# A change to a kernel

A Trainium2 kernel in raw Bass. Each change is traced through the code before it is run; then its result is given, and at the end why.

## The inputs

The reference program's inputs, by name, type and shape:

~~~text
x: float32 [16, 256, 256]
ctx_1024: float32 [16, 256, 256]
L0_xattn_Wq: float32 [256, 256]
L0_xattn_bq: float32 [256]
L0_xattn_Wk: float32 [256, 256]
L0_xattn_bk: float32 [256]
L0_xattn_Wv: float32 [256, 256]
L0_xattn_bv: float32 [256]
L0_xattn_Wo: float32 [256, 256]
L0_xattn_bo: float32 [256]
L0_ffn_w_gate: float32 [704, 256]
L0_ffn_w_up: float32 [704, 256]
L0_ffn_w_down: float32 [256, 704]
L1_ffn_router_weight: float32 [256, 8]
L1_ffn_w1: float32 [8, 256, 704]
L1_ffn_w2: float32 [8, 352, 256]
~~~

## The kernel

This version passes the check below. Parts that the changes do not touch are left out, as marked.

~~~python
from contextlib import ExitStack
import numpy as np
import concourse.bass as bass
from concourse import mybir
F32 = mybir.dt.float32
BF16 = mybir.dt.bfloat16
I32 = mybir.dt.int32
ALU = mybir.AluOpType
ACT = mybir.ActivationFunctionType
X = mybir.AxisListType.X
P = 128
B, S, D = 16, 256, 256
CH = D // P
TT = S // P
NT = B * TT
FF = 704
HALF = FF // 2
FCH = -(-FF // P)
BLK = 16
TOP_LAGS = 5
HEADS, HD = 16, 16
WINDOW = 128
EXPERTS, EF = 8, 352
# ... lines 24 to 26 left out
ROUND_HALF = 1.5 * 2.0 ** 22
ROUND_INT = 1.5 * 2.0 ** 23
EXPONENT = 0x7F800000
TIES_DOWN = 1.0 - 2.0 ** -22
JOBS = 71
ROWS = EXPERTS * NT + EXPERTS
WIDE = D + EXPERTS
LINE = 16
class Consts:
    pass
def layer_norm_scales(nc, dve, var, std_ready, std_value, std, rstd):
# ... lines 38 to 76 stand in the diff
    def psum(name, shape, dt=F32):
        return ctx.enter_context(nc.psum_tensor(name, shape, dt))
# ... lines 79 to 85 stand in the diff
        cols = sb("cols", [P, 3, CH])
        borow = sb("borow", [1, D])
# ... lines 88 to 98 stand in the diff
            def _(sp):
                for j, m in enumerate(("Wq", "Wk", "Wv", "Wo")):
                    sp.dma_start(mats[:, j], w[m].rearrange("(c p) i -> p c i", p=P)).then_inc(loaded, 16)
                for j, m in enumerate(("bq", "bk", "bv")):
                    for c in range(CH):
                        sp.dma_start(cols[:, j, c:c + 1], w[m].rearrange("(c p a) -> c p a", p=P, a=1)[c]).then_inc(loaded, 16)
                sp.dma_start(borow[:], w["bo"].rearrange("(a d) -> a d", a=1)).then_inc(loaded, 16)
                full = (FCH - 1) * P
                for j, m in enumerate(("gate", "up")):
                    sp.dma_start(k.gu[:, j, 0:FCH - 1], w[m][0:full].rearrange("(c p) i -> p c i", p=P)).then_inc(k.ffn_loaded, 16)
                    sp.dma_start(k.gu[0:FF - full, j, FCH - 1], w[m][full:FF]).then_inc(k.ffn_loaded, 16)
                sp.dma_start(k.dn[:], w["down"].rearrange("(c p) f -> p c f", p=P)).then_inc(k.ffn_loaded, 16)
            @block.gpsimd
            def _(pool):
# ... lines 113 to 117 left out
                nc.gpsimd.affine_select(out=k.upper[:], in_=k.ones[:], compare_op=ALU.is_gt, fill=0.0, base=0,
                                        pattern=[[1, P]], channel_multiplier=-1).then_inc(ids, 1)
                nc.gpsimd.affine_select(out=k.maskf[:, 0], in_=k.zeros[:], compare_op=ALU.is_ge, fill=-BIG, base=0,
                                        pattern=[[-1, P]], channel_multiplier=1).then_inc(ids, 1)
                nc.gpsimd.affine_select(out=k.maskf[:, 1], in_=k.zeros[:], compare_op=ALU.is_ge, fill=-BIG, base=0,
                                        pattern=[[1, P]], channel_multiplier=-1).then_inc(ids, 1)
                nc.gpsimd.affine_select(out=k.onecol[:], in_=k.zeros[:, 0:2 * B - 1], compare_op=ALU.not_equal, fill=1.0,
                                        base=-(B - 1), pattern=[[1, 2 * B - 1]], channel_multiplier=0).then_inc(ids, 1)
# ... lines 126 to 133 stand in the diff
                                        channel_multiplier=0).then_inc(ids, 1)
                nc.gpsimd.memset(k.count[:], 0.0)
                pool.drain()
                nc.gpsimd.iota(k.count[0:1, 4], [[B * S, EXPERTS]], base=0, channel_multiplier=0,
                               allow_small_or_imprecise_dtypes=True).then_inc(ids, 1)
                nc.gpsimd.iota(k.bases[:], [[B * S, EXPERTS]], base=0, channel_multiplier=0,
                               allow_small_or_imprecise_dtypes=True).then_inc(ids, 1)
# ... lines 141 to 155 stand in the diff
                dve.wait_ge(loaded, 16 * NLOAD)
                dve.wait_ge(ids, 9)
# ... lines 158 to 208 left out
def stage_correlate(nc, k, x, ctx_in, ctx_heads, lag_rows, ctx_vo, k_parts):
    with ExitStack() as ctx:
        sb, psum, sem = allocators(nc, ctx)
        xt = sb("a_x", [P, 2, TT, D])
        ct = sb("a_ctx", [P, 2, TT, D])
# ... lines 214 to 222 left out
        y = sb("a_y", [P, 2, S + P])
        vo = sb("a_vo", [P, 2, TT, D])
# ... lines 225 to 230 stand in the diff
        ps_y = psum("a_ps_y", [P, 512])
        ps_v = psum("a_ps_v", [P, TT, D])
# ... lines 233 to 243 stand in the diff
        def steps(eng, step):
            with eng.Fori(0, B // 2 - 1) as i:
# ... lines 246 to 249 left out
        ahead = lambda n, d: not isinstance(n, int) or n + d < B
        load = lambda eng, sems, i, p: eng.wait_ge(sems[p % 2], (i + p // 2) * 16 + 16)
# ... lines 252 to 300 stand in the diff
                    act.wait_ge(ld_k[p], i * 16 + 16)
                    after(act, st_k[p], i * 16)
                    nc.scalar.activation(kp[:, p, 0], ck[:, p], ACT.Copy).then_inc(k_hi, 1)
                def key_middle(n, p):
                    act.wait_ge(k_rest, n + 3)
                    nc.scalar.activation(kp[:, p, 1], ckres[:, p], ACT.Copy).then_inc(k_mid, 1)
# ... lines 307 to 332 left out
            def _(dve):
# ... lines 334 to 341 left out
                def normed(n, p):
                    layer_norm_scales(nc, dve, moments, std_ready, n + 1, std[:], rstd[:])
                    after(dve, xT_done, n - 1)
                    for t in range(TT):
# ... lines 346 to 351 stand in the diff
                    dve.wait_ge(g_done, n + 1)
                    dve.wait_ge(y_done, n + 1)
                    for c in range(CH):
                        m = nc.vector.tensor_scalar(g[:, c], ps_g[:, c], k.kbias[:, c:c + 1], None, ALU.add)
# ... lines 356 to 367 stand in the diff
                dve.sem_inc(xn_ready, 2)
                dve.sem_inc(g_out, 1)
                dve.sem_inc(y_out, 1)
                dve.sem_inc(v_out, 1)
# ... lines 372 to 377 stand in the diff
            def _(pe):
                def transposes(i, p, n):
                    load(pe, ld_c, i, p)
# ... lines 381 to 391 left out
                def step(i, p, n):
# ... lines 393 to 413 left out
                    m.then_inc(y_done, 1)
                pe.sem_inc(cT_done, 2)
# ... lines 416 to 425 stand in the diff
        where = sb("l_where", [1, 8], mybir.dt.uint32)
        wheref = sb("l_wheref", [1, 8])
        lag = sb("l_lag", [1, S])
        hit = sb("l_hit", [1, TOP_LAGS, S])
        sel = sb("l_sel", [1, S])
# ... lines 431 to 434 left out
        inv = sb("l_inv", [B, 1])
        e = sb("l_e", [B, S])
        twice = sb("l_twice", [B, 2, S])
# ... lines 438 to 490 stand in the diff
                nc.vector.tensor_scalar(allmean[:], ps_a[:, 0:S], 1.0 / B, None, ALU.mult)
                dve.drain()
# ... lines 493 to 517 left out
def quant_head(nc, dve, src, groups, amax, scale, inv, val, unit):
    n = src.shape[0]
    nc.vector.tensor_reduce(amax, src, X, ALU.max, apply_absolute_value=True)
# ... lines 521 to 525 left out
    nc.vector.scalar_tensor_tensor(out=val, in0=src, scalar=TIES_DOWN, in1=inv.unsqueeze(2).to_broadcast([n, groups, BLK]),
                                   op0=ALU.mult, op1=ALU.mult)
    dve.drain()
# ... lines 529 to 541 stand in the diff
        rstd = sb("b_rstd", [P, 2, TT])
        shift = sb("b_shift", [P, 2, TT])
# ... lines 544 to 558 left out
        ps_h = psum("f_ps_h", [P, 4, 512])
        ps_t = psum("f_ps_t", [P, 2, 4, P])
        ps_d = psum("f_ps_d", [P, 512])
# ... lines 562 to 576 stand in the diff
        xr = lambda n: k.xr[:, bass.ds(n * TT, TT)]
        row = lambda m: k.xr[:, bass.ds(m, 1)].rearrange("p t d -> p (t d)")
# ... lines 579 to 588 left out
        with nc.Block() as block:
            @block.sync
# ... lines 591 to 605 stand in the diff
                    pool.wait_ge(var_ready, n + 1)
                    after(pool, xn_ready, n - 1)
                    pool.sem_inc(k.taken, 1)
# ... lines 609 to 627 left out
                def step(n, i, p):
# ... lines 629 to 632 left out
                    if has(n + 3, B):
# ... lines 634 to 653 stand in the diff
                    for t in range(TT):
                        m = nc.scalar.activation(xn[:, p, t], row(n * TT + t), ACT.Identity, bias=shift[:, p, t:t + 1],
                                                 scale=rstd[:, p, t:t + 1])
                    m.then_inc(xn_ready, 1)
# ... lines 658 to 670 left out
                def step(n, i, p):
# ... lines 672 to 679 left out
                    if has(2 * n + 4, NT):
# ... lines 681 to 687 stand in the diff
                def add(n, i, p):
                    dve.wait_ge(ld[p % 2], (i + p // 2) * 48 + 48)
                    dve.wait_ge(mix_done, n + 1)
                    nc.vector.tensor_tensor(xr(n), ps_o, xt[:, p % 2], ALU.add).then_inc(x1_ready, 1)
# ... lines 692 to 750 left out
            def _(pe):
                def mixed(n, i, p):
                    pe.wait_ge(ld[p % 2], (i + p // 2) * 48 + 48)
                    after(pe, qT_ready, n - 1)
                    after(pe, x1_ready, n)
                    for t in range(TT):
                        for r in range(TT):
# ... lines 758 to 777 stand in the diff
                    for t in range(TT):
                        for c in range(CH):
                            m = nc.tensor.transpose(ps_x[:, t, c], xq[:, t, c * P:(c + 1) * P], k.ident[:])
# ... lines 781 to 800 left out
                def down(m):
# ... lines 802 to 807 left out
                def step(n, i, p):
                    if has(2 * n, NT):
                        h_turn(2 * n, 0)
                    if has(2 * n + 3, NT):
# ... lines 812 to 819 stand in the diff
                        x_turn(n + 2)
# ... lines 821 to 827 left out
def after(eng, sem, value):
    if not isinstance(value, int) or value > 0:
        eng.wait_ge(sem, value)
def stage_window_attention(nc, k, ctx_in, k_parts, q_parts, w1, w2, router, x3n, table, out):
# ... lines 832 to 841 left out
    with ExitStack() as ctx:
        sb, psum, sem = allocators(nc, ctx)
# ... lines 844 to 878 left out
        ps_m = psum("c_ps_m", [P, 2, 512])
# ... lines 880 to 899 left out
        taken = k.taken
        seen = k.seen
# ... lines 902 to 978 left out
        with nc.Block() as block:
            @block.sync
            def _(sp):
                sp.dma_start(cv[:], tok(ctx_in, 0)).then_inc(ld_cv, 16)
                sp.dma_start(wr[:], router.rearrange("(c p) e -> p c e", p=P)).then_inc(wr_loaded, 16)
                for n in range(2):
                    for half in range(2):
                        sp_stack_k(sp, n, n, half)
                for n in range(2):
                    sp_store_q(sp, n)
                    for half in range(2):
                        sp_stack_q(sp, n, n, half)
                sp_load_values(sp, 1)
                steps(sp, lambda *a: sp_step(sp, *a))
                sp_store_x3n(sp, B - 2, 0)
                sp_store_prob(sp, B // 2 - 2, B // 2 - 1, 0, 2 * TT)
                sp_store_x3(sp, B - 1)
                sp_store_x3n(sp, B - 1, 1)
                sp_store_prob(sp, B // 2 - 1, B // 2, 0, TT)
                sp_store_prob(sp, B // 2 - 1, B // 2 + 1, TT, 2 * TT)
                sp.wait_ge(out_stored, 16 * B)
                for p in range(2):
                    sp.wait_ge(x3_stored[p], 16 * (B // 2))
                sp.wait_ge(p_stored, 16 * (B // 2 + 1))
# ... lines 1003 to 1058 left out
            def _(pool):
# ... lines 1060 to 1075 left out
                def step(n, i, p):
                    for g in range(G):
# ... lines 1078 to 1090 left out
                        if p == 1 and earlier(n, 5):
# ... lines 1092 to 1094 left out
                                pool_scatter(pool, g // 5, i - 1)
                            if not has(n + 1) and g in (3, 6):
                                pool_scatter(pool, TT + g // 5, i - 1)
                        if p == 0 and earlier(n, 6) and g in (4, 7):
                            pool_scatter(pool, TT + g // 5, i - 2)
                pool.wait_ge(k.blanked, 16 * 6)
                steps(pool, step)
                last = B // 2 - 1
                pool_count(pool, last - 1, last, last - 1, 0, 2 * TT)
                pool_slots(pool, last - 1, last, (last - 1) * (4 * TT * 16), 0, 2 * TT)
                pool_scatter(pool, 0, last)
# ... lines 1106 to 1540 left out
        sb, psum, sem = allocators(nc, ctx)
        xb = sb("e_x", [P, 2, WIDE])
        gate = sb("e_gate", [P, 2])
# ... lines 1544 to 1550 left out
        ps_h = psum("e_ps_h", [P, 2, 2, 512])
# ... lines 1552 to 1554 left out
        ld = [sem("e_ld0"), sem("e_ld1")]
# ... lines 1556 to 1558 left out
        (tx_done, tx_out, h_done, silu_done, g_ready, tg_done, tg_out, y_done, y_out) = (
            sem("e_" + n) for n in ("tx_done", "tx_out", "h_done", "silu", "g", "tg_done", "tg_out", "y_done", "y_out"))
# ... lines 1561 to 1570 left out
            def _(sp):
                for p in range(2):
                    sp.sem_inc(listed[p], 16)
                with sp.Fori(0, (JOBS + 1) // 2) as i:
                    for p in range(2):
                        n = i * 2 + p
                        first = sp.value_load(k.job_row[0:1, bass.ds(n, 1)], min_val=0, max_val=(ROWS - 1) * P)
                        sp.wait_ge(listed[p], i * 16 + 16)
                        sp.sem_inc(k.seen, 1)
                        sp.dma_start(k.tokens[:, bass.ds(n, 1)].rearrange("p j o -> p (j o)"), table[bass.ds(first, P)]).then_inc(listed[p], 16)
                for p in range(2):
                    sp.wait_ge(listed[p], 16 * ((JOBS + 1) // 2) + 16)
            @block.gpsimd
            def _(pool):
                def gather(i, p, n):
                    pool.wait_ge(idx_ready, n + 1)
                    pool.sem_inc(k.taken, 1)
                    pool.indirect_dma_start(xb[:, p], None, x3n, bass.IndirectOffsetOnAxis(ap=idx[:, p:p + 1], axis=0)).then_inc(ld[p], 16)
                def scatter(i, p, n):
                    pool.wait_ge(y_out, n + 1)
                    pool.sem_inc(k.taken, 1)
                    pool.indirect_dma_start(out, bass.IndirectOffsetOnAxis(ap=row[:, p:p + 1], axis=0), yt[:, p], None,
                                            compute_op=ALU.add).then_inc(added[p], 16)
                for n in range(5):
                    gather(n // 2, n % 2, n)
                gather(0, 1, 5)
                scatter(0, 0, 0)
                with pool.Fori(0, (JOBS - 7) // 2) as i:
                    for p in range(2):
                        gather(i, p, i * 2 + 6 + p)
                        scatter(i, 1 - p, i * 2 + 1 + p)
                gather(0, 0, JOBS - 1)
                for n in range(JOBS - 6, JOBS):
                    scatter(n // 2, n % 2, n)
                for p in range(2):
                    pool.wait_ge(added[p], 16 * ((JOBS + 1 - p) // 2))
                    pool.sem_inc(k.taken, 1)
            @block.scalar
            def _(act):
                def x_out(n, p):
                    act.wait_ge(tx_done, n + 1)
                    nc.scalar.activation(xT[:, p], ps_x[:], ACT.Copy).then_inc(tx_out, 1)
                def g_out(n):
                    act.wait_ge(tg_done, n + 1)
                    after(act, y_done, n)
                    nc.scalar.activation(gT[:, 0:ECH - 1], ps_g[:, 0:ECH - 1], ACT.Copy)
                    r = EF - (ECH - 1) * P
                    nc.scalar.activation(gT[0:r, ECH - 1], ps_g[0:r, ECH - 1], ACT.Copy).then_inc(tg_out, 1)
                def silu(n, p):
                    act.wait_ge(h_done, n + 1)
                    after(act, g_ready, n)
                    nc.scalar.activation(sg[:], ps_h[:, p, 0, 0:EF], ACT.Silu).then_inc(silu_done, 1)
                x_out(0, 0)
                x_out(1, 1)
                silu(0, 0)
                silu(1, 1)
                x_out(2, 0)
                def step(n, i, p):
                    g_out(n - 1)
                    if not isinstance(n, int) or n < JOBS - 1:
                        silu(n + 1, 1 - p)
                    if not isinstance(n, int) or n < JOBS - 2:
                        x_out(n + 2, p)
                steps(act, step)
                g_out(JOBS - 1)
# ... lines 1636 to 1738 left out
def xattn_ffn(nc, x, ctx_in, ctx_heads, Wq, bq, Wk, bk, Wv, bv, Wo, bo, w_gate, w_up, w_down, router, w1, w2, out):
    scratch = lambda name, shape, dt=F32: nc.dram_tensor(name, shape, dt, kind="Internal").ap()
    lag_rows = scratch("lag_rows", (B, P, S + P))
    ctx_vo = scratch("ctx_vo", (B, S, D))
    mix_rows = scratch("mix_rows", (B, 2 * S))
    k_parts = scratch("k_parts", (3, B * HD, HEADS * S), BF16)
    x3n = scratch("x3n", (B * S + P, WIDE))
    table = scratch("table", (ROWS * P, LINE), I32)
    with ExitStack() as ctx:
        sb, psum, sem = allocators(nc, ctx)
        k = Consts()
        k.ident = sb("ident", [P, P])
        k.identb = sb("identb", [P, P], BF16)
        k.ones = sb("ones", [P, P])
# ... lines 1753 to 1756 left out
        k.onecol = sb("onecol", [P, 2 * B - 1])
# ... lines 1758 to 1772 left out
        k.blanked = sem("blanked")
        setup = sem("setup")
        k.seen, k.taken = sem("sp_seen"), sem("pool_taken")
        with nc.Block() as block:
            @block.vector
            def _(dve):
                nc.vector.memset(k.neghalf[:], -0.5).then_inc(setup, 1)
                nc.vector.memset(k.eps[:], EPS).then_inc(setup, 1)
        with ExitStack() as layer0:
            sb0, _, _ = allocators(nc, layer0)
# ... lines 1783 to 1787 left out
            k.ov = sb0("ov", [P, CH, D])
            k.obias = sb0("obias", [P, D])
# ... lines 1790 to 1803 stand in the diff
        k.w_loaded = sem("w_experts")
        stage_window_attention(nc, k, ctx_in, k_parts, q_parts, w1, w2, router, x3n, table, out)
# ... lines 1806 to 1809 left out
def kernel(**inputs):
# ... lines 1811 to 1816 left out
    for name in _INS:
        a = _np.ascontiguousarray(inputs[name])
        arrays[f"in_{name}_dram"] = a
        args.append(nc.dram_tensor(f"in_{name}_dram", a.shape, _mybir.dt.from_np(a.dtype), kind="ExternalInput").ap())
    by_head = _np.ascontiguousarray(_np.asarray(inputs['ctx_1024']).reshape(B, S, HEADS, HD).transpose(0, 3, 2, 1)).reshape(B * HD, HEADS * S)
    arrays["in_ctx_heads_dram"] = by_head
    args.insert(2, nc.dram_tensor("in_ctx_heads_dram", by_head.shape, _mybir.dt.from_np(by_head.dtype), kind="ExternalInput").ap())
# ... lines 1824 to 1827 left out
~~~

## The check

Each version is built for the chip and then run in the instruction-level simulator with its race detector on. The run must end, and the outputs must be finite and agree with the reference within bounds. A version can fail by a data race, a semaphore race, a deadlock, NaN or inf, wrong values, a read of memory that it has not written, or a refusal by the build. The simulator fills memory that was never written with NaN and refuses most reads of bytes that still belong to an earlier tile.

## Change 1, to the kernel above

~~~diff
--- before.py
+++ after.py
@@ -38,39 +38,6 @@
     dve.wait_ge(std_ready, std_value)
     nc.vector.reciprocal(rstd, std)
     dve.drain()
-def fp4_stretch(nc, dve, src, groups, w, meanwhile=None):
-    n = src.shape[0]
-    amax, scale, inv, val, unit, tmp = (a[:n] for a in w)
-    amax, scale, inv = amax[:, 0:groups], scale[:, 0:groups], inv[:, 0:groups]
-    val, unit, tmp = val[:, 0:groups], unit[:, 0:groups], tmp[:, 0:groups]
-    wide = lambda a: a.unsqueeze(2).to_broadcast([n, groups, BLK])
-    nc.vector.tensor_reduce(amax, src, X, ALU.max, apply_absolute_value=True)
-    if meanwhile:
-        meanwhile()
-    dve.drain()
-    nc.vector.tensor_scalar(scale, amax, 1.0 / 6.0, 1e-12, ALU.mult, ALU.max)
-    dve.drain()
-    nc.vector.reciprocal(inv, scale)
-    dve.drain()
-    nc.vector.tensor_scalar(inv, inv, TIES_DOWN, None, ALU.mult)
-    dve.drain()
-    nc.vector.tensor_tensor(val, src, wide(inv), ALU.mult)
-    dve.drain()
-    nc.vector.tensor_scalar(unit.bitcast(I32), val.bitcast(I32), EXPONENT, None, ALU.bitwise_and)
-    dve.drain()
-    nc.vector.tensor_scalar(unit, unit, 1.0, ROUND_HALF, ALU.max, ALU.mult)
-    dve.drain()
-    return nc.vector.tensor_tensor(tmp, val, unit, ALU.add)
-def fp4_settle(engine, seq, out, groups, work):
-    n = out.shape[0]
-    scale, val, unit, tmp = (work[j][:n][:, 0:groups] for j in (1, 3, 4, 5))
-    engine.tensor_tensor(val, tmp, unit, ALU.subtract)
-    seq.drain()
-    return engine.tensor_tensor(out, val, scale.unsqueeze(2).to_broadcast([n, groups, BLK]), ALU.mult)
-def fp4_work(sb, name, groups):
-    return [sb(f"{name}_amax", [P, groups]), sb(f"{name}_scale", [P, groups]), sb(f"{name}_inv", [P, groups]),
-            sb(f"{name}_val", [P, groups, BLK]), sb(f"{name}_unit", [P, groups, BLK]),
-            sb(f"{name}_tmp", [P, groups, BLK])]
 def allocators(nc, ctx):
     def sb(name, shape, dt=F32):
         return ctx.enter_context(nc.sbuf_tensor(name, shape, dt))
@@ -79,7 +46,7 @@
     def sem(name):
         return ctx.enter_context(nc.semaphore(name))
     return sb, psum, sem
-def stage_weights(nc, k, w, x3n, table, out):
+def stage_weights(nc, k, w):
     with ExitStack() as ctx:
         sb, psum, sem = allocators(nc, ctx)
         mats = sb("mats", [P, 4, CH, D])
@@ -88,11 +55,9 @@
         woT = sb("woT", [P, CH, D])
         bvw = sb("bvw", [P, CH, P])
         bqbk = sb("bqbk", [P, CH])
-        unused = sb("unused", [P, ROWS // 4, LINE], I32)
-        blank = sb("blank", [P, WIDE])
         ps = psum("ps_w", [P, 8, 512])
-        loaded, ids, pe_done, evac, wide_ready, blanks = (
-            sem(n) for n in ("w_loaded", "ids", "w_pe", "w_evac", "w_wide", "w_blanks"))
+        loaded, ids, pe_done, evac, wide_ready = (
+            sem(n) for n in ("w_loaded", "ids", "w_pe", "w_evac", "w_wide"))
         NLOAD = 4 + 3 * CH + 1
         with nc.Block() as block:
             @block.sync
@@ -126,8 +91,6 @@
                 pool.wait_ge(ids, 7)
                 nc.gpsimd.tensor_copy(k.identb[:], k.ident[:]).then_inc(ids, 1)
                 nc.gpsimd.tensor_copy(k.mask[:], k.maskf[:]).then_inc(ids, 1)
-                nc.gpsimd.iota(unused[:], [[0, ROWS // 4], [0, LINE]], base=B * S, channel_multiplier=1).then_inc(blanks, 1)
-                nc.gpsimd.memset(blank[:], 0.0).then_inc(blanks, 1)
                 nc.gpsimd.iota(k.numbers[:], [[P, NT], [0, LINE]], base=0, channel_multiplier=1).then_inc(ids, 1)
                 nc.gpsimd.affine_select(out=k.earlier[:], in_=k.ones[:, 0:EXPERTS * EXPERTS].rearrange("p (e f) -> p e f", e=EXPERTS),
                                         compare_op=ALU.is_gt, fill=0.0, base=0, pattern=[[1, EXPERTS], [-1, EXPERTS]],
@@ -141,15 +104,6 @@
                 nc.gpsimd.iota(k.job[:], [[1, JOBS + 1]], base=0, channel_multiplier=0,
                                allow_small_or_imprecise_dtypes=True).then_inc(ids, 1)
                 pool.wait_ge(ids, 14)
-            @block.scalar
-            def _(act):
-                act.wait_ge(blanks, 2)
-                for q in range(4):
-                    rows = table[q * (ROWS // 4) * P:(q + 1) * (ROWS // 4) * P]
-                    act.dma_start(rows.rearrange("(a p) o -> p a o", p=P), unused[:]).then_inc(k.blanked, 16)
-                act.dma_start(x3n[B * S:B * S + P], blank[:]).then_inc(k.blanked, 16)
-                act.dma_start(out[B * S:B * S + P], blank[:, 0:D]).then_inc(k.blanked, 16)
-                act.wait_ge(k.blanked, 16 * 6)
             @block.vector
             def _(dve):
                 nc.vector.memset(k.gu[FF - (FCH - 1) * P:, :, FCH - 1], 0.0)
@@ -225,6 +179,13 @@
         ck = sb("a_ck", [P, 2, TT, S])
         ckres = sb("a_ckres", [P, 2, TT, S])
         kp = sb("a_kp", [P, 2, 3, TT, S], BF16)
+        GU, DN = 2 * FCH * D // BLK // (B // 2), CH * FF // BLK // (B // 2)
+        w_amax, w_scale, w_inv = (sb("a_w_" + n, [P, GU + DN]) for n in ("amax", "scale", "inv"))
+        w_val, w_unit, w_tmp = (sb("a_w_" + n, [P, GU + DN, BLK]) for n in ("val", "unit", "tmp"))
+        gu_groups = k.gu[:].rearrange("p j c (g k) -> p (j c g) k", k=BLK)
+        dn_groups = k.dn[:].rearrange("p c (g k) -> p (c g) k", k=BLK)
+        def weight_parts(i):
+            return ((gu_groups[:, bass.ds(i * GU, GU)], slice(0, GU)), (dn_groups[:, bass.ds(i * DN, DN)], slice(GU, GU + DN)))
         ps_x = psum("a_ps_x", [P, CH, S])
         ps_c = psum("a_ps_c", [P, CH, S])
         ps_g = psum("a_ps_g", [P, CH, S])
@@ -233,11 +194,13 @@
         ld_x = [sem("a_ldx0"), sem("a_ldx1")]
         ld_c = [sem("a_ldc0"), sem("a_ldc1")]
         (var_ready, std_ready, xn_ready, xT_done, xT_out, cT_done, cT_out, g_done, g_out,
-         y_done, y_out, v_done, v_out, stored) = (sem("a_" + n) for n in (
+         y_done, y_out, v_done, v_out) = (sem("a_" + n) for n in (
              "var", "std", "xn", "xT_done", "xT_out", "cT_done", "cT_out", "g_done", "g_out",
-             "y_done", "y_out", "v_done", "v_out", "stored"))
+             "y_done", "y_out", "v_done", "v_out"))
+        w_scaled, w_stretched = sem("a_w_scaled"), sem("a_w_stretched")
         taken = k.taken
-        st_dma = [sem("a_st0"), sem("a_st1")]
+        st_y = [sem("a_sty0"), sem("a_sty1")]
+        st_v = [sem("a_stv0"), sem("a_stv1")]
         ld_k = [sem("a_ldk0"), sem("a_ldk1")]
         st_k = [sem("a_stk0"), sem("a_stk1")]
         k_hi, k_rest, k_mid, k_low = (sem("a_" + n) for n in ("k_hi", "k_rest", "k_mid", "k_low"))
@@ -252,49 +215,76 @@
         with nc.Block() as block:
             @block.sync
             def _(sp):
-                with sp.Fori(0, B // 2) as i:
+                def load_in(n, i, p):
+                    sp.wait_ge(xn_ready, n + 1)
+                    sp.dma_start(xt[:, p], x[bass.ds(n, 1)].rearrange("b (t p) d -> p (b t) d", p=P)).then_inc(ld_x[p], 16)
+                    sp.wait_ge(cT_done, n + 1)
+                    sp.dma_start(ct[:, p], ctx_in[bass.ds(n, 1)].rearrange("b (t p) d -> p (b t) d", p=P)).then_inc(ld_c[p], 16)
+                    sp.wait_ge(k_rest, n + 1)
+                    sp.sem_inc(k.seen, 1)
+                    sp.dma_start(ck[:, p].rearrange("p h t -> p (h t)"),
+                                 ctx_heads[p * P:(p + 1) * P, bass.ds(i * (TT * S), TT * S)]).then_inc(ld_k[p], 16)
+                def store_keys(n, i, p):
+                    sp.wait_ge(k_low, n + 1)
+                    sp.sem_inc(k.seen, 1)
+                    sp.dma_start(k_parts[:, p * P:(p + 1) * P, bass.ds(i * (TT * S), TT * S)].rearrange("s e c -> e s c"),
+                                 kp[:, p].rearrange("p s h t -> p s (h t)")).then_inc(st_k[p], 16)
+                def store_out(n, i, p):
+                    sp.wait_ge(y_out, n + 2)
+                    sp.sem_inc(k.seen, 1)
+                    sp.dma_start(lag_rows[bass.ds(n, 1)].rearrange("b p j -> p (b j)"), y[:, p]).then_inc(st_y[p], 16)
+                    sp.wait_ge(v_out, n + 2)
+                    sp.sem_inc(k.seen, 1)
+                    sp.dma_start(ctx_vo[bass.ds(n, 1)].rearrange("b (t p) d -> p (b t) d", p=P), vo[:, p]).then_inc(st_v[p], 16)
+                def skewed(n, i, p):
+                    sp.wait_ge(st_y[p], i * 16 + 16)
+                    sp.sem_inc(k.seen, 1)
+                    sp.dma_start(k.rows[:, bass.ds(n, 1)].rearrange("p b s -> p (b s)"),
+                                 bass.AP(tensor=lag_rows.tensor, offset=n * (P * (S + P)), ap=[[S + P + 1, P], [1, S]])).then_inc(k.rows_in, 16)
+                for n in range(4):
+                    load_in(n, n // 2, n % 2)
+                    if n == 3:
+                        store_keys(0, 0, 0)
+                        store_out(0, 0, 0)
+                with sp.Fori(0, B // 2 - 2) as i:
                     for p in range(2):
-                        n = i * 2 + p
-                        sp.wait_ge(xn_ready, n + 1)
-                        sp.dma_start(xt[:, p], x[bass.ds(n, 1)].rearrange("b (t p) d -> p (b t) d", p=P)).then_inc(ld_x[p], 16)
-                        sp.wait_ge(cT_done, n + 1)
-                        sp.dma_start(ct[:, p], ctx_in[bass.ds(n, 1)].rearrange("b (t p) d -> p (b t) d", p=P)).then_inc(ld_c[p], 16)
-                        sp.wait_ge(k_rest, n + 1)
-                        sp.sem_inc(k.seen, 1)
-                        sp.dma_start(ck[:, p].rearrange("p h t -> p (h t)"),
-                                     ctx_heads[p * P:(p + 1) * P, bass.ds(i * (TT * S), TT * S)]).then_inc(ld_k[p], 16)
+                        load_in(i * 2 + 4 + p, i + 2, p)
+                        store_keys(i * 2 + 1 + p, i + p, 1 - p)
+                        store_out(i * 2 + 1 + p, i + p, 1 - p)
+                        skewed(i * 2 + p, i, p)
+                for n in range(B - 3, B):
+                    store_keys(n, n // 2, n % 2)
+                    store_out(n, n // 2, n % 2)
+                    skewed(n - 1, (n - 1) // 2, (n - 1) % 2)
+                skewed(B - 1, B // 2 - 1, 1)
+                for p in range(2):
+                    sp.wait_ge(st_v[p], 16 * (B // 2))
+                    sp.wait_ge(st_k[p], 16 * (B // 2))
             @block.gpsimd
             def _(pool):
                 def rest(n, p):
                     pool.wait_ge(k_hi, n + 1)
                     pool.sem_inc(taken, 1)
                     nc.gpsimd.tensor_tensor(ckres[:, p], ck[:, p], kp[:, p, 0], ALU.subtract).then_inc(k_rest, 1)
-                def low(i, n, p):
+                def low(n, p):
                     pool.wait_ge(k_mid, n + 1)
                     pool.sem_inc(taken, 1)
                     nc.gpsimd.tensor_tensor(kp[:, p, 2], ckres[:, p], kp[:, p, 1], ALU.subtract).then_inc(k_low, 1)
-                    pool.wait_ge(k_low, n + 1)
+                def settle_weights(i):
+                    pool.wait_ge(w_stretched, i + 1)
                     pool.sem_inc(taken, 1)
-                    pool.dma_start(k_parts[:, p * P:(p + 1) * P, bass.ds(i * (TT * S), TT * S)].rearrange("s e c -> e s c"),
-                                   kp[:, p].rearrange("p s h t -> p s (h t)")).then_inc(st_k[p], 16)
+                    nc.gpsimd.tensor_tensor(w_val[:], w_tmp[:], w_unit[:], ALU.subtract)
+                    pool.drain()
+                    for part, at in weight_parts(i):
+                        m = nc.gpsimd.tensor_tensor(part, w_val[:, at], w_scale[:, at].unsqueeze(2).to_broadcast([P, at.stop - at.start, BLK]),
+                                                    ALU.mult)
+                    m.then_inc(k.w_settled, 1)
                 pool.sem_inc(k_rest, 2)
-                pool.sem_inc(stored, 2)
                 with pool.Fori(0, B // 2) as i:
                     for p in range(2):
-                        n = i * 2 + p
-                        rest(n, p)
-                        pool.wait_ge(y_out, n + 2)
-                        pool.sem_inc(taken, 1)
-                        pool.dma_start(lag_rows[bass.ds(n, 1)].rearrange("b p j -> p (b j)"), y[:, p]).then_inc(st_dma[p], 16)
-                        pool.wait_ge(v_out, n + 2)
-                        pool.sem_inc(taken, 1)
-                        pool.dma_start(ctx_vo[bass.ds(n, 1)].rearrange("b (t p) d -> p (b t) d", p=P), vo[:, p]).then_inc(st_dma[p], 16)
-                        low(i, n, p)
-                        pool.wait_ge(st_dma[p], i * 32 + 32)
-                        pool.sem_inc(stored, 1)
-                for p in range(2):
-                    pool.wait_ge(st_k[p], 16 * (B // 2))
-                    pool.sem_inc(taken, 1)
+                        rest(i * 2 + p, p)
+                        low(i * 2 + p, p)
+                    settle_weights(i)
             @block.scalar
             def _(act):
                 def key_high(n, i, p):
@@ -346,6 +336,27 @@
                         m = nc.vector.tensor_scalar(xn[:, p, t], xt[:, p, t], moments[:, t, 0:1], rstd[:, t:t + 1],
                                                     ALU.subtract, ALU.mult)
                     m.then_inc(xn_ready, 1)
+                def scale_weights(i):
+                    after(dve, k.w_settled, i)
+                    dve.sem_inc(w_scaled, 1)
+                    for part, at in weight_parts(i):
+                        nc.vector.tensor_reduce(w_amax[:, at], part, X, ALU.max, apply_absolute_value=True)
+                    dve.drain()
+                    nc.vector.tensor_scalar(w_scale[:], w_amax[:], 1.0 / 6.0, 1e-12, ALU.mult, ALU.max)
+                    dve.drain()
+                    nc.vector.reciprocal(w_inv[:], w_scale[:])
+                    dve.drain()
+                    nc.vector.tensor_scalar(w_inv[:], w_inv[:], TIES_DOWN, None, ALU.mult)
+                    dve.drain()
+                    for part, at in weight_parts(i):
+                        nc.vector.tensor_tensor(w_val[:, at], part, w_inv[:, at].unsqueeze(2).to_broadcast([P, at.stop - at.start, BLK]),
+                                                ALU.mult)
+                def stretch_weights():
+                    nc.vector.tensor_scalar(w_unit[:].bitcast(I32), w_val[:].bitcast(I32), EXPONENT, None, ALU.bitwise_and)
+                    dve.drain()
+                    nc.vector.tensor_scalar(w_unit[:], w_unit[:], 1.0, ROUND_HALF, ALU.max, ALU.mult)
+                    dve.drain()
+                    nc.vector.tensor_tensor(w_tmp[:], w_val[:], w_unit[:], ALU.add).then_inc(w_stretched, 1)
                 def step(i, p, n):
                     dve.wait_ge(xT_out, n + 1)
                     nc.vector.tensor_reduce(k.xsum[:, :, bass.ds(n, 1)], xnT[:, p], X, ALU.add)
@@ -356,12 +367,19 @@
                     m.then_inc(g_out, 1)
                     if ahead(n, 2):
                         variance(i, p + 2, n + 2)
-                    dve.wait_ge(stored, n + 1)
+                    if p == 0:
+                        scale_weights(i)
+                    else:
+                        stretch_weights()
+                    after(dve, st_y[p], i * 16)
+                    dve.sem_inc(w_scaled, 1)
                     dve.wait_ge(y_done, n + 2)
                     nc.vector.tensor_copy(y[:, p, 0:S], ps_y[:, 0:S])
                     nc.vector.tensor_copy(y[:, p, S:S + P], ps_y[:, 0:P]).then_inc(y_out, 1)
                     if ahead(n, 2):
                         normed(n + 2, p)
+                    after(dve, st_v[p], i * 16)
+                    dve.sem_inc(w_scaled, 1)
                     dve.wait_ge(v_done, n + 1)
                     nc.vector.tensor_tensor(vo[:, p], ps_v[:], k.obias[:].unsqueeze(1).to_broadcast([P, TT, D]),
                                             ALU.add).then_inc(v_out, 1)
@@ -372,6 +390,7 @@
                 for n in range(2):
                     variance(0, n, n)
                     normed(n, n)
+                dve.wait_ge(k.ffn_loaded, 16 * 5)
                 steps(dve, step)
                 dve.drain()
             @block.tensor
@@ -416,10 +435,10 @@
                 pe.sem_inc(y_done, 1)
                 transposes(0, 0, 0)
                 steps(pe, step)
-def stage_lags(nc, k, lag_rows, mix_rows):
+def stage_lags(nc, k, x, ctx_vo, mix_rows):
     with ExitStack() as ctx:
         sb, psum, sem = allocators(nc, ctx)
-        rows = sb("l_rows", [P, B, S])
+        rows = k.rows
         mean = sb("l_mean", [B, S])
         allmean = sb("l_all", [1, S])
         top = sb("l_top", [1, 8])
@@ -438,53 +457,74 @@
         ps_m = psum("l_ps_m", [B, 512])
         ps_a = psum("l_ps_a", [1, 512])
         ps_b = psum("l_ps_b", [B, 512])
-        loaded, lag_ready, pe_done, mean_ready, sel_ready, z_ready, e_ready, w_ready, stored, stretched, settled = (
-            sem("l_" + n) for n in ("loaded", "lag", "pe", "mean", "sel", "z", "e", "w", "stored", "stretched", "settled"))
-        work = [fp4_work(sb, f"l4{p}", FCH * D // BLK) for p in range(2)]
-        matrices = [(k.gu[:, j].rearrange("p c (g k) -> p (c g) k", k=BLK), FCH * D // BLK) for j in range(2)]
-        matrices.append((k.dn[:].rearrange("p c (g k) -> p (c g) k", k=BLK), CH * FF // BLK))
+        ps_w = psum("l_ps_w", [P, 2, 1024])
+        lag_ready, pe_done, mean_ready, sel_ready, z_ready, e_ready, w_ready, stored, w_turned, w_out = (
+            sem("l_" + n) for n in ("lag", "pe", "mean", "sel", "z", "e", "w", "stored", "w_turned", "w_out"))
+        CHUNKS = 3 * CH
         with nc.Block() as block:
             @block.sync
             def _(sp):
-                skew = bass.AP(tensor=lag_rows.tensor, offset=0, ap=[[S + P + 1, P], [P * (S + P), B], [1, S]])
-                sp.dma_start(rows[:], skew).then_inc(loaded, 16)
+                for n in range(2):
+                    load_mixed(sp, k, x, ctx_vo, n, n)
                 sp.wait_ge(w_ready, 1)
                 sp.dma_start(mix_rows.rearrange("b (r u) -> b r u", r=2), twice[:]).then_inc(stored, 16)
                 sp.wait_ge(stored, 16)
+                for n in range(2):
+                    load_weights(sp, k, mix_rows, n, n)
             @block.gpsimd
             def _(pool):
                 nc.gpsimd.iota(lag[:], [[1, S]], base=0, channel_multiplier=0,
                                allow_small_or_imprecise_dtypes=True).then_inc(lag_ready, 1)
-                for j, (m, groups) in enumerate(matrices):
-                    pool.wait_ge(stretched, j + 1)
-                    pool.sem_inc(k.taken, 1)
-                    fp4_settle(nc.gpsimd, pool, m, groups, work[j % 2]).then_inc(settled, 1)
-                pool.wait_ge(settled, len(matrices))
             @block.tensor
             def _(pe):
-                pe.wait_ge(loaded, 16)
+                def turn_weights(first, end):
+                    for r in range(first, end):
+                        which, c = divmod(r, CH)
+                        after(pe, w_out, r - 1)
+                        flat = ps_w[:, r % 2]
+                        for f in range(FCH):
+                            n = min(P, FF - f * P)
+                            if which < 2:
+                                m = nc.tensor.transpose(flat[:, f * P:f * P + n], k.gu[0:n, which, f, c * P:(c + 1) * P],
+                                                        k.ident[0:n, 0:n])
+                            else:
+                                m = nc.tensor.transpose(flat[0:n, f * P:(f + 1) * P], k.dn[:, c, f * P:f * P + n], k.ident[:])
+                        m.then_inc(w_turned, 1)
+                for c in range(CH):
+                    nc.tensor.matmul(ps_m[:, 0:S], k.xsum[:, c], k.qlag_wide[:, c], start=(c == 0), stop=False)
+                for c in range(CH):
+                    nc.tensor.matmul(ps_m[:, 0:S], k.ones[:, 0:B], k.bqbk_wide[:, c], start=False, stop=False)
+                pe.wait_ge(k.rows_in, 16 * B)
                 for b in range(B):
-                    nc.tensor.matmul(ps_m[:, 0:S], k.onecol[:, B - 1 - b:2 * B - 1 - b], rows[:, b],
-                                     start=(b == 0), stop=False)
-                for c in range(CH):
-                    nc.tensor.matmul(ps_m[:, 0:S], k.xsum[:, c], k.qlag_wide[:, c], start=False, stop=False)
-                for c in range(CH):
-                    m = nc.tensor.matmul(ps_m[:, 0:S], k.ones[:, 0:B], k.bqbk_wide[:, c], start=False, stop=(c == CH - 1))
+                    m = nc.tensor.matmul(ps_m[:, 0:S], k.onecol[:, B - 1 - b:2 * B - 1 - b], rows[:, b], start=False, stop=(b == B - 1))
                 m.then_inc(pe_done, 1)
+                pe.wait_ge(k.w_settled, B // 2)
+                turn_weights(0, 1)
                 pe.wait_ge(mean_ready, 1)
                 nc.tensor.matmul(ps_a[:, 0:S], k.ones[0:B, 0:1], mean[:], start=True, stop=True).then_inc(pe_done, 1)
+                turn_weights(1, 4)
                 pe.wait_ge(sel_ready, 1)
                 nc.tensor.matmul(ps_b[:, 0:S], k.ones[0:1, 0:B], sel[:], start=True, stop=True).then_inc(pe_done, 1)
+                turn_weights(4, CHUNKS)
             @block.scalar
             def _(act):
+                def weights_out(first, end):
+                    for r in range(first, end):
+                        act.wait_ge(w_turned, r + 1)
+                        which, c = divmod(r, CH)
+                        if which < 2:
+                            nc.scalar.activation(k.guT[:, c, which * FF:(which + 1) * FF], ps_w[:, r % 2, 0:FF], ACT.Copy).then_inc(w_out, 1)
+                        else:
+                            src = ps_w[:, r % 2, 0:FCH * P].rearrange("p (f h) -> p f h", f=FCH)
+                            nc.scalar.activation(k.dnT[:, 0:FCH - 1, c * P:(c + 1) * P], src[:, 0:FCH - 1], ACT.Copy)
+                            nc.scalar.activation(k.dnT[0:P // 2, FCH - 1, c * P:(c + 1) * P], src[0:P // 2, FCH - 1],
+                                                 ACT.Copy).then_inc(w_out, 1)
+                weights_out(0, 4)
                 act.wait_ge(z_ready, 1)
                 nc.scalar.activation(e[:], z[:], ACT.Exp, bias=peak[:], accum_out=total[:]).then_inc(e_ready, 1)
+                weights_out(4, CHUNKS)
             @block.vector
             def _(dve):
-                dve.wait_ge(k.ffn_loaded, 16 * 5)
-                for j, (m, groups) in enumerate(matrices):
-                    after(dve, settled, j - 1)
-                    fp4_stretch(nc, dve, m, groups, work[j % 2]).then_inc(stretched, 1)
                 dve.wait_ge(pe_done, 1)
                 nc.vector.tensor_scalar(mean[:], ps_m[:, 0:S], 1.0 / D, None, ALU.mult).then_inc(mean_ready, 1)
                 dve.wait_ge(pe_done, 2)
@@ -529,13 +569,19 @@
     nc.vector.tensor_scalar(unit.bitcast(I32), val.bitcast(I32), EXPONENT, None, ALU.bitwise_and)
     dve.drain()
     return nc.vector.tensor_scalar(unit, unit, 1.0, ROUND_HALF, ALU.max, ALU.mult)
-def stage_mix_ffn(nc, k, x, ctx_vo, mix_rows):
+def load_mixed(sp, k, x, ctx_vo, n, p):
+    sp.dma_start(k.x_in[:, p], x[bass.ds(n, 1)].rearrange("b (t p) d -> p (b t) d", p=P)).then_inc(k.mix_in[p], 16)
+    sp.dma_start(k.vo_in[:, p], ctx_vo[bass.ds(n, 1)].rearrange("b (t p) d -> p (b t) d", p=P)).then_inc(k.mix_in[p], 16)
+def load_weights(sp, k, mix_rows, n, p):
+    sp.dma_start(k.mix[:, p], bass.AP(tensor=mix_rows.tensor, offset=n * (2 * S) + 1,
+                                      ap=[[1, P], [P, TT], [1, S]])).then_inc(k.mix_in[p], 16)
+def stage_mix_ffn(nc, k, x, ctx_vo, mix_rows, x3n, table, out):
     with ExitStack() as ctx:
         sb, psum, sem = allocators(nc, ctx)
         GX, GH = TT * D // BLK, FF // BLK
-        xt = sb("b_x", [P, 2, TT, D])
-        vo = sb("b_vo", [P, 2, TT, D])
-        mix = sb("b_mix", [P, 2, TT, S])
+        xt, vo, mix, ld = k.x_in, k.vo_in, k.mix, k.mix_in
+        unused = sb("unused", [ROWS // 4, P, LINE], I32)
+        blank = sb("blank", [P, WIDE])
         stats = sb("b_stats", [P, TT, 6])
         moments = sb("b_moments", [P, TT, 2])
         spread = sb("b_spread", [P, TT])
@@ -562,15 +608,12 @@
         ps_m = psum("b_ps_m", [P, 512])
         ps_o = ps_m[:].rearrange("p (t d) -> p t d", t=TT)
         ps_x = ps_m[:].rearrange("p (t c k) -> p t c k", t=TT, c=CH)
-        ps_w = ps_h[:].rearrange("p (a b) n -> p a (b n)", a=2)
-        ld = [sem("b_ld0"), sem("b_ld1")]
         (mix_done, x1_ready, var_ready, rstd_ready, shift_ready, xn_ready, x_stretched, xq_ready, xt_done, qT_ready) = (
             sem("b_" + n) for n in ("mix_done", "x1", "var", "rstd", "shift", "xn", "stretched", "xq", "xt_done", "qT"))
         (gate_done, h_done, silu_done, h_free, stretched, hq_ready, t_done, t_out, d_done, x2_ready) = (
             sem("f_" + n) for n in ("gate", "h_done", "silu", "h_free", "stretched", "hq", "t_done", "t_out",
                                     "d_done", "x2"))
-        w_turned, w_out = sem("b_w_turned"), sem("b_w_out")
-        CHUNKS = 3 * CH
+        blanks = sem("b_blanks")
         groups = lambda a: a.rearrange("p t (g k) -> p (t g) k", k=BLK)
         hgroups = lambda a: a.rearrange("p (g k) -> p g k", k=BLK)
         bank = lambda f: ps_t[:, f // 4, f % 4]
@@ -591,15 +634,20 @@
             def _(sp):
                 def load(n, p):
                     after(sp, x1_ready, n - 1)
-                    sp.dma_start(xt[:, p], x[bass.ds(n, 1)].rearrange("b (t p) d -> p (b t) d", p=P)).then_inc(ld[p], 16)
-                    sp.dma_start(vo[:, p], ctx_vo[bass.ds(n, 1)].rearrange("b (t p) d -> p (b t) d", p=P)).then_inc(ld[p], 16)
-                    sp.dma_start(mix[:, p], bass.AP(tensor=mix_rows.tensor, offset=n * (2 * S) + 1,
-                                                    ap=[[1, P], [P, TT], [1, S]])).then_inc(ld[p], 16)
-                for n in range(2):
-                    load(n, n)
-                with sp.Fori(0, B // 2 - 1) as i:
+                    load_mixed(sp, k, x, ctx_vo, n, p)
+                    load_weights(sp, k, mix_rows, n, p)
+                for n in range(2, 4):
+                    load(n, n % 2)
+                sp.wait_ge(blanks, 2)
+                for q in range(2):
+                    rows = table[q * (ROWS // 2) * P:(q + 1) * (ROWS // 2) * P].rearrange("(p a t) o -> p a (t o)", p=ROWS // 4, t=P)
+                    sp.dma_start(rows, unused[:].rearrange("p t o -> p (t o)").unsqueeze(1).to_broadcast([ROWS // 4, 2, P * LINE])).then_inc(k.blanked, 16)
+                sp.dma_start(x3n[B * S:B * S + P], blank[:]).then_inc(k.blanked, 16)
+                sp.dma_start(out[B * S:B * S + P], blank[:, 0:D]).then_inc(k.blanked, 16)
+                with sp.Fori(0, B // 2 - 2) as i:
                     for p in range(2):
-                        load(i * 2 + 2 + p, p)
+                        load(i * 2 + 4 + p, p)
+                sp.wait_ge(k.blanked, 16 * 4)
             @block.gpsimd
             def _(pool):
                 def rstd_of(n, p):
@@ -634,20 +682,11 @@
                         rstd_of(n + 3, 1 - p)
                     if has(2 * n + 3, NT):
                         settle(2 * n + 3, 1)
+                nc.gpsimd.iota(unused[:], [[1, P], [0, LINE]], base=B * S, channel_multiplier=0).then_inc(blanks, 1)
+                nc.gpsimd.memset(blank[:], 0.0).then_inc(blanks, 1)
                 steps(pool, step)
             @block.scalar
             def _(act):
-                def weights():
-                    for r in range(CHUNKS):
-                        act.wait_ge(w_turned, r + 1)
-                        which, c = divmod(r, CH)
-                        if which < 2:
-                            nc.scalar.activation(k.guT[:, c, which * FF:(which + 1) * FF], ps_w[:, r % 2, 0:FF], ACT.Copy).then_inc(w_out, 1)
-                        else:
-                            src = ps_w[:, r % 2, 0:FCH * P].rearrange("p (f h) -> p f h", f=FCH)
-                            nc.scalar.activation(k.dnT[:, 0:FCH - 1, c * P:(c + 1) * P], src[:, 0:FCH - 1], ACT.Copy)
-                            nc.scalar.activation(k.dnT[0:P // 2, FCH - 1, c * P:(c + 1) * P], src[0:P // 2, FCH - 1],
-                                                 ACT.Copy).then_inc(w_out, 1)
                 def normed(n, p):
                     act.wait_ge(shift_ready, n + 1)
                     after(act, x_stretched, n - 1)
@@ -681,7 +720,6 @@
                         silu(2 * n + 4, 0)
                     if has(n + 3, B):
                         normed(n + 3, 1 - p)
-                weights()
                 steps(act, step)
             @block.vector
             def _(dve):
@@ -758,20 +796,6 @@
                             m = nc.tensor.matmul(ps_o[:, t], mix[:, p % 2, r, t * P:(t + 1) * P], vo[:, p % 2, TT - 1 - r],
                                                  start=(r == 0), stop=(r == TT - 1))
                     m.then_inc(mix_done, 1)
-                def weights():
-                    for r in range(CHUNKS):
-                        which, c = divmod(r, CH)
-                        after(pe, w_out, r - 1)
-                        flat = ps_w[:, r % 2]
-                        for f in range(FCH):
-                            n = min(P, FF - f * P)
-                            if which < 2:
-                                m = nc.tensor.transpose(flat[:, f * P:f * P + n], k.gu[0:n, which, f, c * P:(c + 1) * P],
-                                                        k.ident[0:n, 0:n])
-                            else:
-                                m = nc.tensor.transpose(flat[0:n, f * P:(f + 1) * P], k.dn[:, c, f * P:f * P + n], k.ident[:])
-                        m.then_inc(w_turned, 1)
-                    pe.wait_ge(w_out, CHUNKS)
                 def x_turn(n):
                     pe.wait_ge(xq_ready, n + 1)
                     pe.wait_ge(x1_ready, min(n + 2, B) if isinstance(n, int) else n + 2)
@@ -812,8 +836,6 @@
                         hidden(2 * n + 3, n + 1, 1 - p, 1)
                     if has(n + 3, B):
                         mixed(n + 3, i + 1, p + 1)
-                    if isinstance(n, int) and n == -3:
-                        weights()
                     if has(2 * n, NT):
                         down(2 * n)
                     if has(n + 2, B):
@@ -1790,14 +1812,19 @@
             k.gu = sb0("gu", [P, 2, FCH, D])
             k.dn = sb0("dn", [P, CH, FF])
             k.ffn_loaded = sem("ffn_loaded")
+            k.rows = sb0("rows", [P, B, S])
+            k.x_in = sb0("b_x", [P, 2, TT, D])
+            k.vo_in = sb0("b_vo", [P, 2, TT, D])
+            k.mix = sb0("b_mix", [P, 2, TT, S])
+            k.rows_in, k.w_settled = sem("rows_in"), sem("w_settled")
+            k.mix_in = [sem("b_ld0"), sem("b_ld1")]
             k.guT = sb0("guT", [P, CH, 2 * FF])
             k.dnT = sb0("dnT", [P, FCH, D])
             stage_weights(nc, k, {"Wq": Wq, "Wk": Wk, "Wv": Wv, "Wo": Wo, "bq": bq, "bk": bk, "bv": bv, "bo": bo,
-                                  "gate": w_gate, "up": w_up, "down": w_down},
-                          x3n, table, out)
+                                  "gate": w_gate, "up": w_up, "down": w_down})
             stage_correlate(nc, k, x, ctx_in, ctx_heads, lag_rows, ctx_vo, k_parts)
-            stage_lags(nc, k, lag_rows, mix_rows)
-            stage_mix_ffn(nc, k, x, ctx_vo, mix_rows)
+            stage_lags(nc, k, x, ctx_vo, mix_rows)
+            stage_mix_ffn(nc, k, x, ctx_vo, mix_rows, x3n, table, out)
         q_parts = scratch("q_parts", (B, CH, 3, P, S), BF16)
         k.w1 = sb("w1", [P, EXPERTS, CH, 2 * EF])
         k.w2 = sb("w2", [P, EXPERTS, ECH, D])
~~~

### Trace

1. The diff, hunk by hunk.
   - The fp4_stretch, fp4_settle and fp4_work helpers are deleted.
   - stage_weights loses `unused`, `blank`, semaphore `w_blanks`, two Pool fills and the whole scalar block with its six `k.blanked` DMAs.
   - stage_correlate gains buffers w_amax to w_tmp, semaphores w_scaled, w_stretched, st_y and st_v; its stores move from Pool to SP, and SP also fills `k.rows`.
   - DVE gains scale_weights and stretch_weights; Pool gains settle_weights.
   - stage_lags reads `k.rows`, loads x, ctx_vo and mix for rows 0 and 1, and gains the weight transposes through `ps_w`.
   - stage_mix_ffn takes its inputs from `k`, blanks table, x3n and out from SP, and loses weights().
   - The top level declares rows, x_in, vo_in, mix, rows_in, w_settled and mix_in.

2. Sizes. FCH = 6, CH = 2, NT = 32, ROWS = 8·32 + 8 = 264. GU = 2·6·256/16/8 = 24 and DN = 2·704/16/8 = 11, so eight parts cover 192 and 88 groups exactly. The w_ buffers take three times 35·64 = 2240 bytes plus 420. A full space sum cannot be formed from the printed lines.

3. SP schedule in correlate. The prologue loads 0 to 3 and stores 0. `sp.Fori(0, B // 2 - 2)` runs i = 0 to 5: loads 4 to 15, stores 1 to 12, skews 0 to 11. The tail stores 13 to 15 and skews 12 to 15. Slot for n = 2i+1+p is 1-p with index i+p: right for both parities. `skewed` waits st_y[p] ≥ 16i+16, and store n+2 on that slot is issued after skew n, so only one increment can meet it. rows_in ends at 256, which PE waits for (`16 * B`).

4. Can Pool, now held by `pool.wait_ge(w_stretched, i + 1)`, block SP? load_in(2i+4) needs k_rest ≥ 2i+5; with the two initial increments that is rest(2i+2), which follows settle(i), which needs stretch in DVE step 2i+1. Before its stretch that step needs load 2i+3, which is earlier on SP, and the preceding step's y copy, which needs store 2i-2. Store 2i-2 follows load 2i+1. No cycle closes.

5. Weight buffers. scale_weights(i) waits w_settled ≥ i, so Pool has finished reading w_tmp, w_unit and w_scale of part i-1. Pool drains between the subtract and the multiply. DVE drains between its dependent operations, except between the last w_val write (p = 0) and `stretch_weights` reading w_val (p = 1).

6. Does something order that pair? In a middle trip `normed(n + 2, p)` lies between them, and layer_norm_scales contains `dve.drain()`. In the last pass n = 14: `ahead(16)` is false, so neither variance nor normed runs. What lies between is waits, the y copies, the vo add, the xsum reduction and the g adds. The Trainium skill says a semaphore or one intervening DVE operation removed the stale read as measured, and several large operations intervene here. Whether the race detector accepts that distance is not shown. This stays a possible race on one pass.

7. stage_lags. PSUM: ps_w is 8 KiB, four banks, plus ps_m, ps_a, ps_b, seven of eight. Transposes at f·128 never straddle 512. The ps_m group starts with `start=(c == 0)` on xsum and ends on the last b; no other group shares its bank. PE runs turn 0, then 1 to 3, then 4 and 5; ACT evacuates 0 to 3 before waiting z_ready. Turn 4 waits w_out ≥ 3 and turn 5 waits ≥ 4, both reachable: ACT's Exp follows z_ready, which follows sel and ps_b, issued before turn 4. PE's reads of gu and dn follow `pe.wait_ge(k.w_settled, B // 2)` at 8, the last settle.

8. Inputs of the mix stage. mix_in[p] gets 32 from load_mixed and 16 from load_weights, the 48 that `ld` waits expect. mix_rows is read after `stored` ≥ 16; ctx_vo after correlate waited st_v at 128 per slot. load(2) waits x1_ready ≥ 1, so slot 0 is free. The Fori of six trips loads 4 to 15.

9. Blanking. `unused` is [66, 128, 16] int32, 8 KiB, filled by Pool; `blanks` reaches 2 before SP reads. Each half of the table is 132·128 rows, p = 66, a = 2, t = 128; the shapes match and the source merely repeats. Values are B·S + t, the same per-row pattern as before.

10. Count of `k.blanked`. Before: four table DMAs plus x3n plus out, 6·16 = 96, matched by `act.wait_ge(k.blanked, 16 * 6)`. Now: `for q in range(2)` gives two, plus two, so 4·16 = 64, matched by SP's `sp.wait_ge(k.blanked, 16 * 4)`.

11. Who else waits on it? stage_window_attention, untouched by the diff, has in its Pool block `pool.wait_ge(k.blanked, 16 * 6)`, standing before `steps(pool, step)`. It asks for 96. No printed line elsewhere increments k.blanked, and in the old code the six DMAs alone gave exactly 96, the value both waits used. Is there a seventh source? None is printed, and the removed act block was the printed source of the old total. Pool therefore stays at 64 < 96.

12. What follows from a stuck Pool: its step loop, pool_count, pool_slots and pool_scatter never run, so no scatter into the table or the outputs happens, and SP's final waits (`out_stored`, `p_stored`) cannot end the stage either. The block never finishes.

13. Weighing. The wait for 96 against a final 64 holds on every schedule. The undrained w_val pair in the last pass lies earlier in time but is only possible, since long DVE operations separate the two accesses. The forecast is a hang in window attention's Pool block.

Verdict before the run: it deadlocks (chance of passing: 3 in 100).

### Result

The version failed with a data race.

~~~text
RaceCondition: Single-core race (core 0)
READ(a_w_val) without proper synchronization with prior op WRITE(a_w_val) which is DVE instruction #291, but this READ is only synchronized with DVE instructions through #290.
Prior Instruction I-693 : DVE TensorTensor out=[dt.float32@a_w_val_set:[[560, 128], [1, 384]]] in=[dt.float32@gu_set+2688:[[3072, 128], [1, 384]], dt.float32@a_w_inv_set:[[35, 128], [1, 24], [0, 16]]] op=AluOpType.mult 
Current Instruction I-710 : DVE TensorScalarPtr out=[dt.int32@a_w_unit_set:[[560, 128], [1, 560]]] in=[dt.int32@a_w_val_set:[[560, 128], [1, 560]], 2139095040] op0=AluOpType.bitwise_and reverse0=False op1=AluOpType.bypass reverse1=False apply_transpose=False is_tensor_scalar_addr=False is_scalar_tensor_tensor=False is_tensor_tensor_scan=False negate_second_output=False 
~~~

## Trying a fix

Step 6 found this fault: DVE write #291 (I-693, `gu_set+2688`, part 7) against read I-710 of `a_w_val`. A drain opening `stretch_weights` covers every pass. Step 11's separate Pool wait for 96 must ask for 64, the four remaining DMAs' total.

~~~diff
--- before.py
+++ after.py
@@ -353,4 +353,5 @@
                                                 ALU.mult)
                 def stretch_weights():
+                    dve.drain()
                     nc.vector.tensor_scalar(w_unit[:].bitcast(I32), w_val[:].bitcast(I32), EXPONENT, None, ALU.bitwise_and)
                     dve.drain()
@@ -1120,5 +1121,5 @@
                         if p == 0 and earlier(n, 6) and g in (4, 7):
                             pool_scatter(pool, TT + g // 5, i - 2)
-                pool.wait_ge(k.blanked, 16 * 6)
+                pool.wait_ge(k.blanked, 16 * 4)
                 steps(pool, step)
                 last = B // 2 - 1
~~~

The drain stands between both `w_val` multiplies and the `bitwise_and` on every pass, the last included. The Pool wait now matches two table DMAs plus x3n plus out, 64. Neither edit adds a buffer or a semaphore, and a drain waits on DVE alone, so no cycle arises. The remaining risk is a fault behind the first one, such as the space total or a left-out line in the mix stage. Chance of passing: 86 in 100.

The patched version passed the check.

The run confirms the two edits together: the check ends with no race and no stuck Pool wait. It tested neither hunk alone, and the patched version was not run on a chip. The patch cures the race, and the lowered count matches the four DMAs that remain. In the passes where `normed` already drains between the halves, the new drain adds order that is not needed. A drain at the end of `scale_weights` would serve as well.

## Why change 1 failed

Before the change, `fp4_stretch` drained between its `val` product and the `ALU.bitwise_and`. The split kept no drain of its own there, and the one inside `normed` goes missing at n = 14. The message asks for synchronization that covers the write, even on the same engine; distance on the queue does not count.

A wait for at least a count ends only if the increments can reach it. The six old DMAs gave 96 and the four new ones give 64, so the waiter in window attention has to change with them.

On a chip, the Trainium skill's page on VectorE reports that one intervening DVE operation removed such a stale read as measured. Here the y copies, the vo add, the xsum reduction and the g adds intervene, so probably only the checker objects; not run.

The trace in hindsight. Step 6 found the exact pair and pass, but left it as "a possible race on one pass". Step 13 then ranked it below the hang because "long DVE operations separate the two accesses". It took distance on one queue for protection, which fits the chip measurement but not a check with a race detector. The printed code showed the answer: `stretch_weights` drains after its own first operation but not before it, no DVE wait between the halves in the last pass covers the `w_val` writes, and the drains between them depend on `ahead(n, 2)`. The pair is uncovered on every schedule, and it runs before window attention.

Steps 10 to 12 counted correctly. By the printed lines that hang is a second fault, but no run showed it: the race stopped the simulator first, and the patched version already has `16 * 4` in its Pool wait.

To carry over. When one DVE computation is split across two loop steps, find the drain or semaphore between its halves, and check that it still runs in the peeled last pass where guarded work such as `normed` drops out. Under a race detector, an uncovered pair is a certain failure even if other DVE work lies between.
